# A change to a kernel

A Trainium2 kernel in raw Bass. Each change is traced through the code before it is run; then its result is given, and at the end why.

## The inputs

From the reference program:

~~~python
kernel_name = 'mk_xattn_ffn_d1_seqx_r4_693b3c'
~~~

The reference program's inputs, by name, type and shape:

~~~text
x: float32 [8, 512, 256]
ctx_1024: float32 [8, 512, 256]
L0_xattn_Wq: float32 [256, 256]
L0_xattn_Wkv: float32 [256, 512]
L0_xattn_Wout: float32 [256, 256]
L0_xattn_bout: float32 [256]
L0_ffn_q_node_w: float32 [15, 256]
L0_ffn_q_node_b: float32 [15]
L0_ffn_q_w1: float32 [16, 256, 64]
L0_ffn_q_b1: float32 [16, 64]
L0_ffn_q_w2: float32 [16, 64, 256]
L0_ffn_q_b2: float32 [16, 256]
L0_ffn_k_node_w: float32 [15, 256]
L0_ffn_k_node_b: float32 [15]
L0_ffn_k_w1: float32 [16, 256, 64]
L0_ffn_k_b1: float32 [16, 64]
L0_ffn_k_w2: float32 [16, 64, 256]
L0_ffn_k_b2: float32 [16, 256]
L0_ffn_v_node_w: float32 [15, 256]
L0_ffn_v_node_b: float32 [15]
L0_ffn_v_w1: float32 [16, 256, 64]
L0_ffn_v_b1: float32 [16, 64]
L0_ffn_v_w2: float32 [16, 64, 256]
L0_ffn_v_b2: float32 [16, 256]
~~~

## The kernel

This version passes the check below. Parts that the changes do not touch are left out, as marked.

~~~python
from contextlib import ExitStack
import concourse.bass as bass
from concourse import mybir
F32 = mybir.dt.float32
F32R = mybir.dt.float32r
I32, U32 = mybir.dt.int32, mybir.dt.uint32
BF16 = mybir.dt.bfloat16
ALU = mybir.AluOpType
ACT = mybir.ActivationFunctionType
AX = mybir.AxisListType
P = 128
B, N, D = 8, 512, 256
H = 16
DH = D // H
HG = 4
G = H // HG
T = N // P
KC = D // P
J = 2 * N
JT = J // P
LEAVES, LEAF_W, NODES = 16, 64, 15
BR = 3
# ... lines 23 to 29 left out
BW = D + LEAF_W
W1, W2 = LEAVES * KC * LEAF_W, LEAVES * D
NR = 16
PARTS = 3
# ... lines 34 to 40 left out
UNITS = G * JT
STILES = H * T
LEAD = 28
S_PER_UNIT = (3, 2, 2, 2, 2, 2, 1, 1)
TAIL = STILES - G * sum(S_PER_UNIT)
STACK = 2 * len(PAIRS)
M_AT = 4
FRONT = [("cT",), ("xT",), ("q",), ("k", 0), ("k", 1)]
# ... lines 49 to 52 left out
def row_tiles(n, count, more):
    tiles = [divmod(m, STILES) for m in range(n, n + count)]
    return [(k, m) for k, m in tiles if k == 0 or more]
def unit_tiles(u, more):
    return row_tiles(LEAD + sum(S_PER_UNIT) * (u // JT) + sum(S_PER_UNIT[:u % JT]), S_PER_UNIT[u % JT], more)
def tail_tile(part):
    return divmod(STILES + LEAD - TAIL + part, STILES)
class Route:
    def __init__(self, stats, norm, yT, node, one, rank, start, page, pos, scatters):
# ... lines 62 to 71 stand in the diff
        s = [("s",) + n for n in unit_tiles(u, more)]
        keys += s[:1]
        if u % JT == 1 and u > JT:
            keys += [("oT", u // JT - 1)]
        keys += s[1:]
        if more and u in FRONT_AT:
            keys += [FRONT_AT[u]]
        if where in ROUTES:
            keys += ROUTES[where].d.get(u, [])
    if not more:
        return keys + [("oT", G - 1), ("dT",), ("out", 0), ("out", 1)]
    s = [("s",) + tail_tile(n) for n in range(TAIL)]
    return keys + [("oT", G - 1)] + s[:2] + [("dT",)] + s[2:] + [("out", 0), ("out", 1)]
V_KEYS = [("v", n) for n in range(len(V_TILES))]
def uses_a(more, where):
    keys = []
    for u in range(UNITS):
        if u + 1 < UNITS or more:
            keys += [("e", (u + 1) % UNITS, h) for h in range(HG)]
        if u % JT == M_AT and (u // JT + 1 < G or more):
            keys += [("m", (u // JT + 1) % G)]
        if where in ROUTES:
            keys += ROUTES[where].a.get(u, [])
    return keys + (V_KEYS if more else [])
def route_uses(table):
    return [key for u in sorted(table) for key in table[u]]
def chain_steps(where):
# ... lines 99 to 105 left out
    more, steps = where in ("first", "batch"), []
    for u in range(UNITS):
        here = unit_tiles(u, more)
# ... lines 109 to 114 left out
        if more and u == STATS_AT:
            steps += [("ln", 0), ("ln", 1)]
    steps += [("oT", G - 1)]
    if more:
# ... lines 119 to 121 left out
class Order:
    def __init__(self, before, first, batch, last, tail):
        self.per, self.number, self.start = len(batch), {}, {}
        at = 0
        for where, keys, b, times in (("before", before, 0, 1), ("first", first, 0, 1), ("batch", batch, 1, B - 2),
                                      ("last", last, B - 1, 1), ("tail", tail, B, 1)):
# ... lines 128 to 133 left out
    def begin(self, at):
        return at[1] * self.per + self.start[at[0]]
class Ring(Order):
# ... lines 137 to 141 left out
    def wait_free(self, engine, at, key, emptied, source=None):
# ... lines 143 to 145 left out
        elif at[0] != "before" or number[key] >= self.slots:
            engine.wait_ge(emptied, self.count(at, key) - self.slots)
RING_D = Ring(2, FRONT + [("s", 0, n) for n in range(LEAD)], uses_d(True, "first"), uses_d(True, "batch"),
              uses_d(False, "last"), route_uses(ROUTES["tail"].d))
RING_A = Ring(3, V_KEYS + [("m", 0)] + [("e", 0, h) for h in range(HG)], uses_a(True, "first"), uses_a(True, "batch"),
              uses_a(False, "last"), route_uses(ROUTES["tail"].a))
CHAIN = Order(*(chain_steps(where) for where in ("before", "first", "batch", "last")), [])
ROUTE_LINKS = ["stats", "aggregate", "scan", "carry", "counts", "tiles", "step", "grown", "pages", "offset", "first", "end",
               "page"]
def program(nc, x, ctx, wq, wkv, wout, bout, c_ident, c_mask, c_leaf, c_path, c_part, c_node, c_gate, c_bias, w1_tables,
            w2_tables, out):
    keep = ExitStack()
    with keep:
        def sem(name):
            return keep.enter_context(nc.semaphore(name))
# ... lines 161 to 172 left out
        work = sb("work", [P, 6656])
        y1 = sb("y1", [P, T, D])
        biases = sb("biases", [P, BR, BW], BF16)
        leaf_c = sb("leaf_c", [LR * BR, 2 * LR * BR + BR * NR * PARTS + BR + 1 + TILES + NR * BR])
        pages = sb("pages", [LR * BR, NR * BR])
        d_full, d_done = sem("d_full"), sem("d_done")
        a_full, a_done = sem("a_full"), sem("a_done")
        x_loaded, ctx_loaded = sem("x_loaded"), sem("ctx_loaded")
        wq_loaded, wkv_loaded, wout_loaded = sem("wq_loaded"), sem("wkv_loaded"), sem("wout_loaded")
        ident_loaded, const_loaded, zeros_set = sem("ident_loaded"), sem("const_loaded"), sem("zeros_set")
        route_loaded, route_set, node_loaded = sem("route_loaded"), sem("route_set"), sem("node_loaded")
# ... lines 184 to 189 stand in the diff
        pool_setup, dve_setup, cleared = sem("pool_setup"), sem("dve_setup"), sem("cleared")
        ones_set = sem("ones_set")
        w_high, w_split = sem("w_high"), sem("w_split")
        var1, rstd1_done, xn_done = sem("var1"), sem("rstd1_done"), sem("xn_done")
        residual_loaded, res_done = sem("residual_loaded"), sem("res_done")
        c_high, x_high, heads_high = sem("c_high"), sem("x_high"), sem("heads_high")
        part1_done, part2_done, parts_done = sem("part1_done"), sem("part2_done"), sem("parts_done")
        stacked = [sem(f"stacked{g}") for g in range(G)]
        max_split, mrow_stacked = sem("max_split"), sem("mrow_stacked")
        masked, pv_done, pv_copied = sem("masked"), sem("pv_done"), sem("pv_copied")
        x1_stored = sem("x1_stored")
        chain = sem("chain")
# ... lines 202 to 207 left out
        def flat(array):
            return array.rearrange("p a b -> p (a b)")
        def both(array, *index):
            return tuple(array[(slice(None), part) + index] for part in (0, 1))
        def product(pe, dst, pairs, first=True, last=True):
            passes = [(w[i], m[j]) for w, m in pairs for i, j in ((1, 0), (0, 1), (0, 0))]
            for n, (w, m) in enumerate(passes):
                mm = pe.matmul(dst, w, m, start=first and n == 0, stop=last and n == len(passes) - 1)
# ... lines 216 to 231 left out
        def scatter_rows(pool, b, n):
            r, t = divmod(n, T)
            at = T * (b - 1) + t
            pool.indirect_dma_start(sorted_in, bass.IndirectOffsetOnAxis(ap=place[:, r, at:at + 1], axis=0),
                                    y1[:, t, :], None).then_inc(scattered[r], 16)
# ... lines 237 to 239 left out
        def low_part(dve, low, src, high):
            return dve.tensor_tensor(low, src, high.bitcast(F32), ALU.subtract)
        def statistics(dve, src, var, signal, at, link, name="ln"):
            for t in range(T):
                last = dve.bn_stats(st[:, t, :], src[:, t, :])
            link(at, (name, 0), last)
            dve.memset(carrier_v[:, 0:1], 0.0)
            for t in range(T):
                last = dve.bn_aggr(mv[:, t, :], st[:, t, :])
            link(at, (name, 1), last)
            dve.tensor_scalar(var[:, :], mv[:, :, 1], EPS, None, ALU.add).then_inc(signal, 1)
        def normalise(dve, src, dst, signal):
            for t in range(T):
                last = dve.tensor_scalar(dst[:, t, :], src[:, t, :], mv[:, t, 0:1], rstd[:, t:t + 1],
                                         ALU.subtract, ALU.mult)
            last.then_inc(signal, 1)
        with ExitStack() as es:
# ... lines 257 to 262 left out
            x1s = sb1("x1s", [P, T, D])
# ... lines 264 to 267 left out
            part_c = sb1("part_c", [P, PARTS])
            gates, zero_b = sb1("gates", [NR * BR, N], BF16), sb1("zero_b", [LR * BR, N], BF16)
            onehot_p, rank_p = sb1("onehot", [P, N], BF16), sb1("rank", [P, N])
            shift, position = sb1("shift", [P, N]), sb1("position", [P, N])
            onehot, rank = onehot_p[0:LR * BR, :], rank_p[0:LR * BR, :]
            st2, mv2 = sb1("st2", [P, T, 6]), sb1("mv2", [P, T, 2])
            ve2, rstd2, negmean = sb1("ve2", [P, T]), sb1("rstd2", [P, T]), sb1("negmean", [P, T])
# ... lines 275 to 281 left out
            parts = work[:, 0:4608].bitcast(BF16).rearrange("p (c s n) -> p c s n", c=PARTS, s=3)
            x_in = work[:, 4608:5632].rearrange("p (t d) -> p t d", t=T)
            xn = work[:, 5632:6656].rearrange("p (t d) -> p t d", t=T)
            ctx_in = sb1("ctx_in", [P, T, D])
# ... lines 286 to 289 left out
            o_sb = sb1("o_sb", [P, T, D])
            pv_sb = sb1("pv_sb", [P, N])
            rest = sb1("rest", [P, J])
# ... lines 293 to 303 left out
            rowmax = sb1("rowmax", [P, G, T, HG])
            mx2 = sb1("mx2", [P, G, T, 2, HG], BF16)
            mrow = sb1("mrow", [2 * HG, N], BF16)
            rinv = sb1("rinv", [P, G, T, HG])
# ... lines 308 to 314 stand in the diff
            def d_slot(at, key):
                return ps_d[:, RING_D.slot(at, key), :]
            def a_slot(at, key):
                return ps_a[:, RING_A.slot(at, key), :]
            block = es.enter_context(nc.Block())
            @block.sync
            def _(sp):
                def load(dst, src, signal):
                    sp.dma_start(dst, src).then_inc(signal, 16)
                load(x_in, rows_of(x, 0), x_loaded)
                load(identf[:, :], c_ident, ident_loaded)
                load(ctx_in[:, :, :], rows_of(ctx, 0), ctx_loaded)
                load(maskf, c_mask, const_loaded)
                load(bias[:, :], bout.partition_broadcast(P), const_loaded)
                def clear(n):
# ... lines 330 to 332 left out
                    load(rows.rearrange("(s p) d -> p s d", p=P),
                         zeros[:, :].unsqueeze(1).broadcast_to([P, ZERO_CHUNK, D]), cleared)
                def stack(g, sides="qk"):
                    rows = slice(HG * DH * (g % 2), HG * DH * (g % 2 + 1))
                    heads = slice(HG * g, HG * (g + 1))
                    for n, (qp, kp) in enumerate(PAIRS):
                        terms = slice(DH * n, DH * (n + 1))
                        f = g // 2
                        if "q" in sides:
                            load(qs[terms, heads, :], parts[rows, qp, 0, N * f:N * (f + 1)], stacked[g])
                        if "k" in sides:
                            load(ks[terms, heads, :], parts[rows, kp, 1 + f, :], stacked[g])
                def max_rows(at, g):
                    sp.wait_ge(a_done, RING_A.count(at, ("m", g)))
                    for k in range(2):
                        load(qs[SK + k:SK + k + 1, HG * g:HG * (g + 1), :],
                             mrow[HG * k:HG * (k + 1), :], mrow_stacked)
                def store(at):
                    sp.wait_ge(d_done, RING_D.count(at, ("out", 1)))
                    load(rows_of(x1_dram, at[1]), x1s[:, :, :], x1_stored)
                def load_residual(b):
                    load(res[:, :, :], rows_of(x, b), residual_loaded)
                load_residual(0)
                load(leaf_c[:, :], c_leaf, route_loaded)
                load(path[:, :], c_path, route_loaded)
                load(node[:, :, :], c_node, node_loaded)
                load(nb[:, :], c_gate, node_loaded)
                load(part_c[:, :], c_part, node_loaded)
                sp.wait_ge(parts_done, 1)
                stack(0, "q")
                sp.wait_ge(parts_done, 2)
                stack(0, "k")
                stack(1)
                sp.wait_ge(parts_done, 3)
                stack(2)
                max_rows(("before", 0), 0)
                stack(3)
                sp.wait_ge(zeros_set, 1)
                def batch(at):
                    b = at[1]
                    sp.wait_ge(xn_done, b + 1)
                    load(x_in, rows_of(x, b + 1), x_loaded)
                    clear(4 * b)
                    sp.wait_ge(pv_done, UNITS * b + 1)
                    load(ctx_in[:, :, :], rows_of(ctx, b + 1), ctx_loaded)
                    clear(4 * b + 1)
                    max_rows(at, 1)
                    clear(4 * b + 2)
                    max_rows(at, 2)
                    sp.wait_ge(parts_done, 3 * b + 5)
                    stack(0)
                    clear(4 * b + 3)
                    sp.wait_ge(pv_done, UNITS * b + 2 * JT)
                    stack(1)
                    max_rows(at, 3)
                    sp.wait_ge(pv_done, UNITS * b + 3 * JT)
                    stack(2)
                    max_rows(at, 0)
                    sp.wait_ge(pv_done, UNITS * b + 4 * JT)
                    stack(3)
                    store(at)
                    load_residual(b + 1)
                    if b == 1:
                        load(flat(w2q[:, :, :]), w2_tables[0], w2q_loaded)
                batch(("first", 0))
# ... lines 398 to 410 stand in the diff
            def _(pool):
                pool.memset(half[:, :], -0.5).then_inc(pool_setup, 1)
                pool.wait_ge(pool_setup, 1)
                pool.wait_ge(var1, 1)
# ... lines 415 to 421 left out
                pool.memset(rank_p[:, :], 0.0).then_inc(route_set, 1)
                pool.memset(onehot_p[:, :], 0.0).then_inc(route_set, 1)
                def rstd_1(b):
                    pool.wait_ge(var1, b + 1)
                    pool.tensor_tensor(rstd[:, :], ve[:, :], half[:, :], ALU.pow).then_inc(rstd1_done, 1)
                def residual(b):
                    pool.wait_ge(residual_loaded, 16 * (b + 1))
# ... lines 429 to 437 stand in the diff
                    for t in range(T):
                        last = pool.tensor_scalar(y1[:, t, :], x1s[:, t, :], negmean[:, t:t + 1], rstd2[:, t:t + 1],
                                                  ALU.add, ALU.mult)
                    last.then_inc(y_done, 1)
                def positions(b):
                    pool.wait_ge(page_set, b)
                    pool.tensor_scalar(shift[:, :], rank_p[:, :], tile[:, 12:13], tile[:, 10:11], ALU.is_gt,
                                       ALU.mult).then_inc(p_links, 1)
                    pool.wait_ge(p_links, 2 * b - 1)
                    pool.tensor_tensor(shift[:, :], shift[:, :], rank_p[:, :], ALU.add).then_inc(p_links, 1)
                    pool.wait_ge(p_links, 2 * b)
                    pool.tensor_tensor(position[:, :], shift[:, :], onehot_p[:, :], ALU.mult).then_inc(pos_set, 1)
                def scatter(b, n):
# ... lines 451 to 454 left out
                    scatter_rows(pool, b, n)
                def route(where, b, u):
                    plan = ROUTES[where]
                    if u == plan.norm:
                        normalise_2(b)
                    if u == plan.page:
                        positions(b)
                    for n in plan.scatters.get(u, ()):
                        scatter(b, n)
                def causal(at, u):
                    if u % JT >= T:
                        pool.wait_ge(a_done, RING_A.count(at, ("e", u, HG - 1)))
                        pool.tensor_tensor(carrier_p[:, u:u + 1], half[:, 0:1], half[:, 0:1], ALU.add)
# ... lines 468 to 471 left out
                def third_part(b, n):
                    pool.wait_ge(part2_done, 3 * b + n + 1)
                    pool.tensor_tensor(parts[:, 2, n, :], rest[:, :], parts[:, 1, n, :],
                                       ALU.subtract).then_inc(parts_done, 1)
                for n in range(3):
                    third_part(0, n)
                pool.wait_ge(parts_done, 3)
# ... lines 479 to 481 left out
                def batch(at, routed):
                    b = at[1]
                    for u in range(UNITS):
                        causal(at, u)
                        if u in THIRD_AT:
                            third_part(b + 1, THIRD_AT.index(u))
                        if u == STATS_AT:
                            rstd_1(b + 1)
# ... lines 490 to 496 stand in the diff
                for b in range(1, B - 1):
# ... lines 498 to 510 stand in the diff
            def _(act):
                def high(at, key, dst, signal):
                    act.wait_ge(d_full, RING_D.count(at, key))
                    act.activation(dst, d_slot(at, key), ACT.Copy).then_inc(signal, 1)
                def weight_high(n):
                    raw, split, loaded = weights[n]
                    act.wait_ge(loaded, 16)
                    act.activation(flat(split[:, 0, :, :]), raw, ACT.Copy).then_inc(w_high, 1)
# ... lines 519 to 533 left out
                def front(at, key):
                    if key == ("xT",):
                        high(at, key, flat(xnT[:, 0, :, :]), x_high)
                    elif key == ("cT",):
                        high(at, key, flat(cT[:, 0, :, :]), c_high)
                    else:
                        high(at, key, parts[:, 0, FRONT.index(key) - 2, :], part1_done)
# ... lines 541 to 551 left out
                def route(at, u):
                    for key in ROUTES[at[0]].a.get(u, []):
# ... lines 554 to 557 left out
                def attention(at, more, routed):
                    b = at[1]
                    for u in range(UNITS):
                        if u + 1 < UNITS or more:
                            exps(at, u + 1)
                        if u % JT == M_AT and (u // JT + 1 < G or more):
                            g = u // JT + 1
                            max_row(at, g % G, G * b + g)
                        if more and u in FRONT_AT:
                            front(at, FRONT_AT[u])
                        if u % JT == JT - 1:
                            g = u // JT
                            act.wait_ge(pv_done, UNITS * b + u + 1)
                            if g > 0:
                                act.wait_ge(d_full, RING_D.count(at, ("oT", g - 1)))
                            act.activation(pv_sb[:, :], ps_o[:, :], ACT.Copy).then_inc(pv_copied, 1)
# ... lines 574 to 601 left out
                attention(("last", B - 1), False, True)
                for u in range(UNITS):
                    route(("tail", B), u)
            @block.vector
            def _(dve):
# ... lines 607 to 609 left out
                def take(at, key):
                    dve.wait_ge(d_full, RING_D.count(at, key))
                    return d_slot(at, key)
                def done(at, key):
                    dve.wait_ge(d_done, RING_D.count(at, key))
                def weight_low(n):
                    raw, split, loaded = weights[n]
                    dve.wait_ge(w_high, n + 1)
                    low_part(dve, flat(split[:, 1, :, :]), raw, flat(split[:, 0, :, :])).then_inc(w_split, 1)
# ... lines 619 to 624 left out
                def row_max(at, tile):
# ... lines 626 to 628 left out
                    dve.tensor_reduce(rowmax[:, h // HG, t, h % HG:h % HG + 1], s[:, 0:N + P * (t + 1)], AX.X,
                                      ALU.max, negate=True).then_inc(d_done, 1)
                    if n % (HG * T) == HG * T - 1:
                        g = h // HG
                        done(at, ("s", later, n))
                        link(at, ("mx", later, g), dve.tensor_copy(mx2[:, g, :, 0, :], rowmax[:, g, :, :]))
                        dve.tensor_tensor(mx2[:, g, :, 1, :], rowmax[:, g, :, :], mx2[:, g, :, 0, :],
                                          ALU.subtract).then_inc(max_split, 1)
                def normalise_heads(at, g):
                    s = take(at, ("oT", g))[:, 0:N].rearrange("p (t h c) -> p t h c", t=T, h=HG)
                    link(at, ("oT", g), dve.reciprocal(rinv[:, g, :, :], s[:, :, :, DH]))
                    dst = o_sb[:, :, HG * DH * g:HG * DH * (g + 1)].rearrange("p t (h c) -> p t h c", h=HG)
                    dve.tensor_tensor(dst, s[:, :, :, 0:DH],
                                      rinv[:, g, :, :].unsqueeze(3).broadcast_to([P, T, HG, DH]),
                                      ALU.mult).then_inc(d_done, 1)
                def low(at, key, split, signal, value):
                    s = take(at, key)
                    dve.wait_ge(signal, value)
                    low_part(dve, flat(split[:, 1, :, :]), s, flat(split[:, 0, :, :])).then_inc(d_done, 1)
                def front(at, key, b):
                    if key == ("xT",):
                        low(at, key, xnT, x_high, b + 1)
                    elif key == ("cT",):
                        low(at, key, cT, c_high, b + 1)
                    else:
                        s, n = take(at, key), FRONT.index(key) - 2
                        dve.wait_ge(part1_done, 3 * b + n + 1)
                        if n > 0:
                            dve.wait_ge(parts_done, 3 * b + n)
                        dve.tensor_tensor(rest[:, :], s, parts[:, 0, n, :], ALU.subtract).then_inc(d_done, 1)
                        done(at, key)
# ... lines 660 to 676 stand in the diff
                                      ALU.is_ge).then_inc(d_done, 1)
                def ranks(at, b):
                    dve.wait_ge(a_done, RING_A.count(at, ("one",)))
                    rlink(b, "scan", dve.tensor_tensor_scan(rank, onehot, zero_b[:, :], base, ALU.add, ALU.add))
                    rlink(b, "carry", dve.tensor_tensor(carry, rank[:, N - 1:N], first, ALU.subtract))
                    rlink(b, "counts", dve.tensor_scalar(fewer[:, :], steps_c, carry, None, ALU.is_lt))
                    rlink(b, "tiles", dve.tensor_reduce(has, fewer[:, :], AX.X, ALU.add))
                    dve.tensor_tensor(new, has, had, ALU.subtract).then_inc(new_set, 1)
                def starts(at):
                    s = take(at, ("start",))
                    dve.tensor_copy(start, s[0:LR * BR, 0:1]).then_inc(d_done, 1)
                def pages_of(at, b):
                    done(at, ("start",))
                    dve.wait_ge(new_set, b)
                    dve.scalar_tensor_tensor(out=thresh, in0=had, scalar=float(P), in1=first, op0=ALU.mult, op1=ALU.add)
                    dve.tensor_tensor(end, start, new, ALU.add)
# ... lines 693 to 698 stand in the diff
                                             op0=ALU.is_lt, op1=ALU.mult)
                    rlink(b, "pages", dve.tensor_tensor(grown, many, step, ALU.mult))
                    rlink(b, "offset", dve.tensor_tensor(offset, offset, grown, ALU.add))
                    rlink(b, "first", dve.scalar_tensor_tensor(out=first, in0=offset, scalar=float(P), in1=first_c, op0=ALU.mult,
                                                               op1=ALU.add))
                    dve.tensor_tensor(base, carry, first, ALU.add)
                    rlink(b, "end", dve.tensor_copy(had, has))
                    rlink(b, "page", dve.tensor_tensor(pages[:, :], pages[:, :], inside[:, :], ALU.add))
                def places(at, b):
                    s = take(at, ("pos",))[:, 0:T * LR * BR].rearrange("p (t r l) -> p t r l", t=T, r=BR)
                    dve.tensor_reduce(place_f[:, :, :].rearrange("p r t -> p t r"), s, AX.X, ALU.add).then_inc(d_done, 1)
                    done(at, ("pos",))
                    dve.tensor_copy(place[:, :, T * (b - 1):T * b], place_f[:, :, :]).then_inc(place_set, 1)
                def route(at, u):
# ... lines 713 to 718 stand in the diff
                        elif key == ("start",):
                            starts(at)
                        elif key[0] == "pos":
                            places(at, b)
                    if u == plan.rank:
# ... lines 724 to 732 stand in the diff
                        if u % JT == 1 and u > JT:
                            normalise_heads(at, u // JT - 1)
                        for tile in here[1:]:
                            row_max(at, tile)
                        if more and u in FRONT_AT:
                            front(at, FRONT_AT[u], b + 1)
                        if more and u == STATS_AT:
                            stats_1(at, b + 1)
                        if more and u == NORM_AT:
# ... lines 742 to 744 left out
                    normalise_heads(at, G - 1)
                    if more:
# ... lines 747 to 749 left out
                    if more:
                        row_max(at, tail_tile(2))
                        row_max(at, tail_tile(3))
                    dve.wait_ge(res_done, b + 1)
                    if at[0] != "first":
                        dve.wait_ge(y_done, b)
                        dve.wait_ge(x1_stored, 16 * b)
                    for c in range(2):
# ... lines 758 to 763 stand in the diff
                normalise_1(0)
                weight_low(0)
                weight_low(1)
                front(at0, ("cT",), 0)
                front(at0, ("xT",), 0)
# ... lines 769 to 780 left out
                dve.wait_ge(node_loaded, 16 * 3)
                dve.tensor_copy(path_b[:, :], path[:, :]).then_inc(dve_setup, 1)
                dve.tensor_copy(first, first_c).then_inc(dve_setup, 1)
                dve.tensor_copy(base, first_c).then_inc(dve_setup, 1)
                attention(("first", 0), True, False)
# ... lines 786 to 806 stand in the diff
            def _(pe):
                def open_d(at, key, source=None):
                    RING_D.wait_free(pe, at, key, d_done, source)
                    return d_slot(at, key)
# ... lines 811 to 831 left out
                def key_scores(at, u, heads):
                    if u % JT == 0 and heads[0] == 0:
                        pe.wait_ge(mrow_stacked, 32 * (G * at[1] + u // JT + 1))
# ... lines 835 to 841 left out
                def weigh(at, u):
# ... lines 843 to 845 left out
                    if jt == 0 and g > 0:
                        pe.wait_ge(pv_copied, G * b + g)
                    if u == 0:
                        pe.wait_ge(a_done, RING_A.begin(at))
                    elif jt < T:
                        pe.wait_ge(a_done, RING_A.count(at, ("e", u, HG - 1)))
                    else:
                        pe.wait_ge(masked, G * T * b + T * g + jt - T + 1)
# ... lines 854 to 857 left out
                def turn_heads(at, g):
                    pe.wait_ge(pv_copied, G * at[1] + g + 1)
                    s = open_d(at, ("oT", g))
                    for t in range(T):
                        mm = pe.transpose(s[:, tiles(t)], pv_sb[:, tiles(t)], identf[:, :])
                    mm.then_inc(d_full, 1)
                def front(at, key, b):
# ... lines 865 to 867 left out
                    elif key == ("cT",):
                        pe.wait_ge(ctx_loaded, 16 * (b + 1))
                        mm = turn_rows(pe, open_d(at, key), ctx_in)
                    elif key == ("q",):
                        if at[0] != "before":
                            pe.wait_ge(stacked[G - 1], 16 * STACK * b)
# ... lines 874 to 883 left out
                def values(at, n):
                    s = open_a(at, ("v", n))
                    for i, tile in enumerate(V_TILES[n]):
                        src = (cT, xnT)[tile // T]
                        mm = product(pe, s[:, D * i:D * (i + 1)],
                                     [(both(src, k, tiles(tile % T)), both(wkv_sb, k, slice(D, 2 * D)))
# ... lines 890 to 898 stand in the diff
                    s = open_d(at, ("node",))
                    pe.wait_ge(a_done, RING_A.count(at, ("yT", KC - 1)))
                    for k in range(KC):
                        mm = pe.matmul(s[0:NR * BR, 0:N], node[:, k, :], yT_f[:, k, :], start=(k == 0), stop=(k == KC - 1))
                    mm.then_inc(d_full, 1)
                def choose(at):
                    s = open_a(at, ("one",))
                    pe.wait_ge(d_done, RING_D.count(at, ("node",)))
# ... lines 907 to 912 left out
                def turn_positions(at, b):
                    s = open_d(at, ("pos",))
                    pe.wait_ge(pos_set, b)
                    for t in range(T):
                        mm = pe.transpose(s[:, LR * BR * t:LR * BR * (t + 1)], position[0:LR * BR, tiles(t)],
                                          identf[0:LR * BR, 0:LR * BR])
                    mm.then_inc(d_full, 1)
                def route(at, u):
                    b, plan = at[1], ROUTES[at[0]]
                    for key in plan.a.get(u, []):
# ... lines 923 to 926 left out
                    for key in plan.d.get(u, []):
                        if key == ("node",):
                            decide(at)
                        elif key == ("start",):
# ... lines 931 to 936 left out
                def attention(at, more, routed):
                    b = at[1]
                    for u in range(UNITS):
                        tiles_here = unit_tiles(u, more)
                        for k in range(2):
                            if k == 1 and u - 1 in FRONT_AT:
                                weigh(at, u)
                            if u + 1 < UNITS or more:
# ... lines 945 to 951 left out
                        if u % JT == M_AT and (u // JT + 1 < G or more):
                            g = u // JT + 1
                            turn_max(at, g % G, G * b + g + 1)
# ... lines 955 to 963 left out
                    turn_heads(at, G - 1)
                    if more:
# ... lines 966 to 968 left out
                    turn_rows(pe, open_d(at, ("dT",), ("oT", G - 1)), o_sb).then_inc(d_full, 1)
                    if more:
# ... lines 971 to 1008 left out
                for b in range(1, B - 1):
                    attention(("batch", b), True, True)
                attention(("last", B - 1), False, True)
                for u, count in enumerate((0, 0, 32, 5, 4, 0, 14, 0, 24)):
                    keep_warm(count)
                    route(("tail", B), u)
                keep_warm(36)
        with ExitStack() as es:
            def sb2(name, shape, dt=F32):
                return es.enter_context(nc.sbuf_tensor(name, shape, dt))
# ... lines 1019 to 1024 stand in the diff
            b1 = sb2("b1", [P, (ALL_SLOTS + 1) // 2])
            leaf_of = sb2("leaf_of", [1, BR, NR * BR], I32)
            w1s = sb2("w1s", [P, DEEP, 2, KC, LEAF_W])
            w2s = sb2("w2s", [P, DEEP, 2, D])
# ... lines 1029 to 1059 left out
            def _(sp):
                def load_pair(p):
                    if p in (0, SLOTS // 2, SLOTS):
                        r = p // (SLOTS // 2)
                        sp.wait_ge(scattered[r], 16 * T * B)
                    if p >= LOADS:
                        sp.wait_ge(t_full, p - LOADS + 1)
                    n = len(members(p))
                    sp.dma_start(y_in[:, p % LOADS, 0:n, :], pair_rows(sorted_in, p)).then_inc(in_loaded[p % LOADS], 16)
                def store_pair(p):
                    sp.wait_ge(o_done, p + 1)
                    n = len(members(p))
                    sp.dma_start(pair_rows(sorted_out, p), o_out[:, p % OUTS, 0:n, :]).then_inc(out_stored[p % OUTS], 16)
                for p in range(LOADS):
                    load_pair(p)
                load_table(sp, flat(w2[1][:, :, :]), w2_tables[1], w2k_loaded)
                load_table(sp, flat(w2[2][:, :, :]), w2_tables[2], w2v_loaded)
# ... lines 1077 to 1081 left out
                for n in range(OUTS):
                    sp.wait_ge(out_stored[n], 16 * len(range(n, PAIRS2, OUTS)))
            @block.gpsimd
            def _(pool):
# ... lines 1086 to 1088 left out
                for p in range(PAIRS2):
                    for a in members(p):
# ... lines 1091 to 1094 left out
                            pool.wait_ge(w2v_loaded, 16)
                        leaf = pool.value_load(leaf_of[0:1, r, s:s + 1], min_val=0, max_val=LEAVES - 1)
                        if p >= DEEP and a == 0:
                            pool.wait_ge(l2_full, p - DEEP + 1)
                        pool.tensor_copy(w1s[:, p % DEEP, a, :, :].rearrange("p k h -> p (k h)"),
# ... lines 1100 to 1107 stand in the diff
                    n = len(members(p))
                    act.wait_ge(t_full, p + 1)
                    if p >= YT:
                        act.wait_ge(l1_full, p - YT + 1)
                    act.activation(yT[:, p % YT, 0:n, :, :].rearrange("p a k n -> p (a k n)"),
# ... lines 1113 to 1127 left out
            def _(dve):
                dve.wait_ge(leaf_full, 1)
                dve.tensor_copy(flat(leaf_of[:, :, :]), ps[0:1, 7, 0:BR * NR * BR]).then_inc(leaf_set, 1)
                dve.wait_ge(spread_full, 1)
                for a in range(2):
                    dve.tensor_copy(flat(chosen[bias_rows(a), :, :]), ps[bias_rows(a), 6, 0:BR * NR * BR]).then_inc(chosen_set, 1)
# ... lines 1134 to 1146 left out
            def _(pe):
# ... lines 1148 to 1157 left out
                for r in range(BR):
                    for a in range(2):
                        mm = pe.matmul(ps[half(a), 5, SLOTS * r:SLOTS * (r + 1)], biases[bias_rows(0), r, D:BW],
# ... lines 1161 to 1200 left out
        with ExitStack() as es:
# ... lines 1202 to 1220 left out
            sum_done, y_full, y_done = sem3("sum_done"), sem3("y3_full"), sem3("y3_done")
# ... lines 1222 to 1237 left out
            def _(sp):
                def load(b):
                    sp.dma_start(res[:, b % 2, :, :], rows_of(x1_dram, b)).then_inc(res_loaded[b % 2], 16)
                load(0)
                load(1)
                for b in range(B):
                    sp.wait_ge(y_done, T * (b + 1))
                    sp.dma_start(rows_of(out, b), res[:, b % 2, :, :]).then_inc(out_stored[b % 2], 16)
                    if b + 2 < B:
                        sp.wait_ge(out_stored[b % 2], 16 * (b // 2 + 1))
                        load(b + 2)
                for k in range(2):
                    sp.wait_ge(out_stored[k], 16 * (B // 2))
# ... lines 1251 to 1292 left out
            def _(dve):
# ... lines 1294 to 1299 left out
                def maxima(b, t):
# ... lines 1301 to 1306 left out
                    dve.tensor_scalar(nmaxs[:, b % 2, t:t + 1], nmax[:, b % 2, t:t + 1], SCALE2, None,
                                      ALU.mult).then_inc(x_max, 1)
                for n in range(4):
                    turned(0, n)
                for b in range(B):
# ... lines 1312 to 1323 left out
                    for t in range(T):
                        dve.wait_ge(y_full, T * b + t + 1)
                        dve.scalar_tensor_tensor(out=res[:, b % 2, t, :], in0=y_slot(b, t), scalar=rs2[:, b % 2, t:t + 1],
                                                 in1=res[:, b % 2, t, :], op0=ALU.mult, op1=ALU.add).then_inc(y_done, 1)
            @block.tensor
            def _(pe):
# ... lines 1330 to 1353 left out
                def weigh(b, t):
                    if T * b + t >= 2:
                        pe.wait_ge(y_done, T * b + t - 1)
# ... lines 1357 to 1372 left out
def constants():
# ... lines 1374 to 1397 left out
    part = np.zeros((P, PARTS), np.float32)
# ... lines 1399 to 1443 left out
~~~

## The check

Each version is built for the chip and then run in the instruction-level simulator with its race detector on. The run must end, and the outputs must be finite and agree with the reference within bounds. A version can fail by a data race, a semaphore race, a deadlock, NaN or inf, wrong values, a read of memory that it has not written, or a refusal by the build. The simulator fills memory that was never written with NaN and refuses most reads of bytes that still belong to an earlier tile. The race detector takes semaphore waits and drains, with what follows from them, as order. Queue order serves between TensorE's matmuls and transposes, except in the row-tile case below; on another engine it does not order a compute instruction's write after an earlier compute instruction's read, whatever the distance. It also counts as data races, when nothing orders them, two engines on one PSUM bank and 32-partition quadrant, reads included; two matmuls from different row tiles of one tiling mode into one bank and quadrant; and two Pool instructions in which different Q7 cores both read or both write the same 16 partitions, the cores being counted from each operand's start partition. A wait on an engine's compute instruction covers its earlier compute instructions. Most reads of SBUF or PSUM bytes last written under another tensor's name are refused, padding included.

## Change 1, to the kernel above

~~~diff
--- before.py
+++ after.py
@@ -62,10 +62,13 @@
         self.stats, self.norm, self.rank, self.page, self.scatters = stats, norm, rank, page, scatters
         self.a = {yT: [("yT", k) for k in range(KC)], one: [("one",)]}
         self.d = {node: [("node",)], start: [("start",)], pos: [("pos",)]}
-ROUTES = {"batch": Route(12, 16, 17, 18, 19, 20, 22, 23, 27, {}),
-          "last": Route(6, 8, 9, 10, 11, 12, 13, 16, 18, {19: (0, 1), 24: (2, 3, 4), 25: (5, 6, 7), 26: (8, 9), 27: (10, 11)}),
+ROUTES = {"batch": Route(14, 16, 18, 19, 20, 21, 22, 23, 27, {}),
+          "last": Route(7, 9, 10, 11, 12, 13, 14, 16, 18,
+                        {19: (0, 1), 20: (2,), 21: (3,), 22: (4,), 23: (5,), 24: (6, 7), 25: (8, 9), 26: (10,), 27: (11,)}),
           "tail": Route(0, 1, 2, 3, 4, 5, 6, 7, 8, {})}
-LATE = {0: (0, 1, 2), 1: (3, 4, 5), 2: (6, 7, 8), 3: (9, 10, 11)}
+LATE = {"batch": {0: (0, 1), 1: (2, 3), 2: (4, 5), 3: (6,), 8: (7, 8), 9: (9,), 11: (10, 11)},
+        "last": {0: (0, 1), 1: (2, 3), 2: (4, 5), 3: (6,), 4: (7,), 5: (8,), 6: (9,), 7: (10, 11)}}
+BIAS_AT = (24, 25, 26, 27)
 def uses_d(more, where):
     keys = []
     for u in range(UNITS):
@@ -184,6 +187,7 @@
         w1_loaded, bias_loaded, bias_split = sem("w1_loaded"), sem("bias_loaded"), sem("bias_split")
         page_set, shifted, p_links = sem("page_set"), sem("shifted"), sem("p_links")
         y_var, y_rstd, y_done, links = sem("y_var"), sem("y_rstd"), sem("y_done"), sem("links")
+        y_tail, q_links = sem("y_tail"), sem("q_links")
         new_set, pos_set, place_set = sem("new_set"), sem("pos_set"), sem("place_set")
         scattered = [sem(f"scattered{r}") for r in "qkv"]
         w2q_loaded = sem("w2q_loaded")
@@ -308,7 +312,7 @@
             carrier_p = sb1("carrier_p", [P, UNITS])
             bias_raw, bias_rem = rest[:, 0:BR * BW], flat(ctx_in[:, :, :])[:, 0:BR * BW]
             bias_p = [part.bitcast(BF16)[:, 0:BR * BW] for part in
-                      (flat(o_sb[:, :, :])[:, 0:N], flat(o_sb[:, :, :])[:, N:2 * N], pv_sb[:, :])]
+                      (flat(ctx_in[:, :, :])[:, N:2 * N], rest[:, N:2 * N], rest[:, 0:N])]
             raw_q, raw_kv, raw_out = shared[:, 0:512], shared[:, 512:1536], shared[:, 1536:2048]
             maskf = shared[:, 6016:6144]
             weights = [(raw_q, wq_sb, wq_loaded), (raw_kv, wkv_sb, wkv_loaded), (raw_out, wout_sb, wout_loaded)]
@@ -398,13 +402,14 @@
                 for b in range(1, B - 1):
                     batch(("batch", b))
                 at = ("last", B - 1)
-                for g in range(1, G):
+                max_rows(at, 1)
+                sp.wait_ge(parts_done, 3 * B)
+                load(bias_raw, c_bias, bias_loaded)
+                for g in range(2, G):
                     max_rows(at, g)
                 for g in range(G):
                     sp.wait_ge(stacked[g], 16 * STACK * B)
                 load(work[:, 0:BR * W1], w1_tables, w1_loaded)
-                sp.wait_ge(parts_done, 3 * B)
-                load(bias_raw, c_bias, bias_loaded)
                 store(at)
                 sp.wait_ge(x1_stored, 16 * B)
             @block.gpsimd
@@ -429,9 +434,11 @@
                     for t in range(T):
                         last = pool.tensor_tensor(res[:, t, :], res[:, t, :], bias[:, :], ALU.add)
                     last.then_inc(res_done, 1)
-                def normalise_2(b):
+                def inverse_2(b):
                     pool.wait_ge(y_var, b)
                     pool.tensor_tensor(rstd2[:, :], ve2[:, :], half[:, :], ALU.pow).then_inc(y_rstd, 1)
+                def normalise_2(b):
+                    inverse_2(b)
                     pool.wait_ge(y_rstd, b)
                     for r in range(BR if b > 1 else 0):
                         pool.wait_ge(scattered[r], 16 * T * (b - 1))
@@ -490,7 +497,7 @@
                         if u == 2 * JT + 1:
                             residual(b)
                         if routed:
-                            for n in LATE.get(u, ()) if b > 1 else ():
+                            for n in LATE["batch"].get(u, ()) if b > 1 else ():
                                 scatter(b - 1, n)
                             route("batch", b, u)
                 batch(("first", 0), False)
@@ -498,13 +505,12 @@
                     batch(("batch", b), True)
                 for u in range(UNITS):
                     causal(("last", B - 1), u)
-                    for n in LATE.get(u, ()):
+                    for n in LATE["last"].get(u, ()):
                         scatter(B - 2, n)
                     if u == 2 * JT + 1:
                         residual(B - 1)
                     route("last", B - 1, u)
-                normalise_2(B)
-                positions(B)
+                inverse_2(B)
                 for n in range(T):
                     scatter(B, n)
             @block.scalar
@@ -660,17 +666,36 @@
                         dve.tensor_copy(parts[:, 1, n, :], rest[:, :]).then_inc(part2_done, 1)
                 def rlink(b, name, ins):
                     ins.then_inc(links, 1)
+                    rlinked(b, name)
+                def rlinked(b, name):
                     dve.wait_ge(links, len(ROUTE_LINKS) * (b - 1) + ROUTE_LINKS.index(name) + 1)
                 def stats_2(at, b):
-                    dve.wait_ge(d_done, RING_D.begin(at))
-                    for t in range(T):
-                        last = dve.bn_stats(st2[:, t, :], x1s[:, t, :])
-                    rlink(b, "stats", last)
+                    if at[0] != "tail":
+                        dve.wait_ge(d_done, RING_D.begin(at))
+                        for t in range(T):
+                            last = dve.bn_stats(st2[:, t, :], x1s[:, t, :])
+                        last.then_inc(links, 1)
+                    rlinked(b, "stats")
                     for t in range(T):
                         last = dve.bn_aggr(mv2[:, t, :], st2[:, t, :])
                     rlink(b, "aggregate", last)
                     dve.tensor_scalar(negmean[:, :], mv2[:, :, 0], -1.0, None, ALU.mult)
                     dve.tensor_scalar(ve2[:, :], mv2[:, :, 1], EPS, None, ALU.add).then_inc(y_var, 1)
+                def normalise_tail():
+                    dve.wait_ge(y_rstd, B)
+                    for r in range(BR):
+                        dve.wait_ge(scattered[r], 16 * T * (B - 1))
+                    for t in range(T):
+                        dve.tensor_scalar(y1[:, t, :], x1s[:, t, :], negmean[:, t:t + 1], rstd2[:, t:t + 1],
+                                          ALU.add, ALU.mult).then_inc(y_tail, 1)
+                def positions_tail(b):
+                    dve.wait_ge(page_set, b)
+                    dve.tensor_scalar(shift[:, :], rank_p[:, :], tile[:, 12:13], tile[:, 10:11], ALU.is_gt,
+                                      ALU.mult).then_inc(q_links, 1)
+                    dve.wait_ge(q_links, 1)
+                    dve.tensor_tensor(shift[:, :], shift[:, :], rank_p[:, :], ALU.add).then_inc(q_links, 1)
+                    dve.wait_ge(q_links, 2)
+                    dve.tensor_tensor(position[:, :], shift[:, :], onehot_p[:, :], ALU.mult).then_inc(pos_set, 1)
                 def decisions(at):
                     s = take(at, ("node",))
                     dve.tensor_scalar(gates[:, :], s[0:NR * BR, 0:N], nb[:, 0:1], 0.0, ALU.add,
@@ -693,6 +718,8 @@
                     rlink(b, "step", dve.scalar_tensor_tensor(out=step, in0=start, scalar=had, in1=offset,
                                                               op0=ALU.subtract, op1=ALU.subtract))
                     dve.tensor_scalar(step_p, step, float(P), None, ALU.mult).then_inc(page_set, 1)
+                    if b == B:
+                        positions_tail(b)
                     dve.tensor_scalar(many, new, 0.0, None, ALU.is_gt)
                     rlink(b, "grown", dve.tensor_scalar(inside[:, :], slots_c, start, None, ALU.is_ge))
                     dve.scalar_tensor_tensor(out=inside[:, :], in0=slots_c, scalar=end, in1=inside[:, :],
@@ -713,6 +740,8 @@
                     b, plan = at[1], ROUTES[at[0]]
                     if u == plan.stats:
                         stats_2(at, b)
+                    if u == plan.norm and b == B:
+                        normalise_tail()
                     for key in plan.d.get(u, []):
                         if key == ("node",):
                             decisions(at)
@@ -724,9 +753,31 @@
                         ranks(at, b)
                     if u == plan.page:
                         pages_of(at, b)
+                def split_bias(part):
+                    if part == 0:
+                        dve.wait_ge(bias_loaded, 16)
+                        dve.tensor_copy(bias_p[0], bias_raw).then_inc(bias_split, 1)
+                        dve.wait_ge(bias_split, 1)
+                        dve.tensor_tensor(bias_rem, bias_raw, bias_p[0], ALU.subtract).then_inc(bias_split, 1)
+                    elif part == 1:
+                        dve.wait_ge(bias_split, 2)
+                        dve.tensor_copy(bias_p[1], bias_rem).then_inc(bias_split, 1)
+                        dve.wait_ge(bias_split, 3)
+                        dve.tensor_tensor(bias_p[2], bias_rem, bias_p[1], ALU.subtract).then_inc(bias_split, 1)
+                    elif part == 2:
+                        dve.tensor_scalar(bias_p[0], bias_p[0], part_c[:, 0:1], None, ALU.mult).then_inc(bias_split, 1)
+                        dve.wait_ge(bias_split, 5)
+                        dve.scalar_tensor_tensor(out=bias_p[1], in0=bias_p[1], scalar=part_c[:, 1:2], in1=bias_p[0],
+                                                 op0=ALU.mult, op1=ALU.add).then_inc(bias_split, 1)
+                    else:
+                        dve.wait_ge(bias_split, 6)
+                        dve.scalar_tensor_tensor(out=flat(biases[:, :, :]), in0=bias_p[2], scalar=part_c[:, 2:3],
+                                                 in1=bias_p[1], op0=ALU.mult, op1=ALU.add).then_inc(bias_split, 1)
                 def attention(at, more, routed):
                     b = at[1]
                     for u in range(UNITS):
+                        if not more and u in BIAS_AT:
+                            split_bias(BIAS_AT.index(u))
                         here = unit_tiles(u, more)
                         for tile in here[:1]:
                             row_max(at, tile)
@@ -758,6 +809,12 @@
                         s = take(at, ("out", c)).rearrange("p (t d) -> p t d", d=D)[:, 0:2, :]
                         two = slice(2 * c, 2 * c + 2)
                         dve.tensor_tensor(x1s[:, two, :], res[:, two, :], s, ALU.add).then_inc(d_done, 1)
+                        if not more:
+                            done(at, ("out", c))
+                            for t in range(2 * c, 2 * c + 2):
+                                last = dve.bn_stats(st2[:, t, :], x1s[:, t, :])
+                    if not more:
+                        last.then_inc(links, 1)
                 at0 = ("before", 0)
                 dve.memset(ps_o[:, :], 0.0).then_inc(dve_setup, 1)
                 stats_1(at0, 0)
@@ -786,21 +843,6 @@
                 for b in range(1, B - 1):
                     attention(("batch", b), True, True)
                 attention(("last", B - 1), False, True)
-                dve.wait_ge(bias_loaded, 16)
-                dve.tensor_copy(bias_p[0], bias_raw).then_inc(bias_split, 1)
-                dve.wait_ge(bias_split, 1)
-                dve.tensor_tensor(bias_rem, bias_raw, bias_p[0], ALU.subtract).then_inc(bias_split, 1)
-                dve.wait_ge(bias_split, 2)
-                dve.tensor_copy(bias_p[1], bias_rem).then_inc(bias_split, 1)
-                dve.wait_ge(bias_split, 3)
-                dve.tensor_tensor(bias_p[2], bias_rem, bias_p[1], ALU.subtract).then_inc(bias_split, 1)
-                dve.tensor_scalar(bias_p[0], bias_p[0], part_c[:, 0:1], None, ALU.mult).then_inc(bias_split, 1)
-                dve.wait_ge(bias_split, 5)
-                dve.scalar_tensor_tensor(out=bias_p[1], in0=bias_p[1], scalar=part_c[:, 1:2], in1=bias_p[0], op0=ALU.mult,
-                                         op1=ALU.add).then_inc(bias_split, 1)
-                dve.wait_ge(bias_split, 6)
-                dve.scalar_tensor_tensor(out=flat(biases[:, :, :]), in0=bias_p[2], scalar=part_c[:, 2:3], in1=bias_p[1],
-                                         op0=ALU.mult, op1=ALU.add).then_inc(bias_split, 1)
                 for u in range(UNITS):
                     route(("tail", B), u)
             @block.tensor
@@ -890,9 +932,12 @@
                                       for k in range(KC)])
                     mm.then_inc(a_full, 1)
                 def turn_2(at, b, k):
-                    pe.wait_ge(y_done, b)
+                    if b < B:
+                        pe.wait_ge(y_done, b)
                     s = open_a(at, ("yT", k))
                     for t in range(T):
+                        if b == B:
+                            pe.wait_ge(y_tail, t + 1)
                         mm = pe.transpose(s[:, tiles(t)], y1[:, t, tiles(k)], identf[:, :])
                     mm.then_inc(a_full, 1)
                 def decide(at):
@@ -1019,6 +1064,7 @@
             def sem2(name):
                 return es.enter_context(nc.semaphore(name))
             DEEP, LOADS, YT, HID, OUTS = 4, 8, 3, 3, 6
+            SCATTER_AT = (4, 7, 10, 13, 17, 21, 25, 29)
             HALF = P // 2
             w2 = [w2q, sb2("w2k", [P, LEAVES, D]), sb2("w2v", [P, LEAVES, D])]
             chosen = sb2("chosen", [P, BR, NR * BR], BF16)
@@ -1100,8 +1146,8 @@
                                          work[:, W1 * r:W1 * (r + 1)][:, bass.ds(leaf * (KC * LEAF_W), KC * LEAF_W)])
                         last = pool.tensor_copy(w2s[:, p % DEEP, a, :], flat(w2[r][:, :, :])[:, bass.ds(leaf * D, D)])
                     last.then_inc(weights_set, 1)
-                    if DEEP <= p < DEEP + (BR - 1) * T:
-                        scatter_rows(pool, B, p - DEEP + T)
+                    if p in SCATTER_AT:
+                        scatter_rows(pool, B, SCATTER_AT.index(p) + T)
             @block.scalar
             def _(act):
                 def turned(p):
~~~

### Trace

1. The diff in order.
 - `ROUTES`, `LATE`, `BIAS_AT`: route units, the units where the Pool queue issues scatters 0..11, and the units of the bias split.
 - New semaphores `y_tail`, `q_links`.
 - `bias_p`: moves from `o_sb`/`pv_sb` to `ctx_in[:, N:2N]`, `rest[:, N:2N]`, `rest[:, 0:N]`.
 - SP: the bias load into `rest` moves ahead of most last-batch loads.
 - Pool: `inverse_2` is split from `normalise_2`; the tail keeps only `inverse_2(B)` and the four scatters.
 - DVE: `stats_2` in the tail skips bn_stats. `normalise_tail`, `positions_tail` and `split_bias` are new, bn_stats follows each last "out", and the old split block goes.
 - PE: `turn_2` waits on `y_tail` for b == B.
 - Phase 2: `SCATTER_AT` replaces the range.

2. Scatter tables. `LATE["batch"]` lists 0..11 in order by u = 11, before norm at 16. `LATE["last"]` ends at u = 7, before norm at 9. `ROUTES["last"]` issues 0,1 / 2 / 3 / 4 / 5 / 6,7 / 8,9 / 10 / 11, which is all twelve, starting at 19 after pos at 18. Each branch still gets T scatters per batch, so `16 * T * (b - 1)` remains reachable.

3. Bias load. `sp.wait_ge(parts_done, 3 * B)`: three before the batches plus three per batch for B-1 batches gives 3B. The third-part instruction is the last reader of `rest`, and the DVE copy read it before raising `part2_done`. Within the batches `front` runs only with `more`, so nothing else writes `rest` in the last batch before the split. The old wait that preceded the load into `work` also stays ahead of it. The load is ordered.

4. Sizes of the split. BW = 256 + 64 = 320, so BR * BW = 960. `bias_raw` is `rest` fp32 columns 0..959. `bias_rem` is `flat(ctx_in)` fp32 columns 0..959. Each `bias_p` has 960 bf16 = 480 fp32 columns: `bias_p[0]` is `ctx_in` columns 512..991, `bias_p[1]` is `rest` 512..991, `bias_p[2]` is `rest` 0..479. `bias_p[0]` and `bias_rem` share `ctx_in` columns 512..959. Is `bias_p[0]` still needed once `bias_rem` is written?

5. Running the split by hand.
 - Part 0 writes `bias_p[0]` (split = 1), then `dve.tensor_tensor(bias_rem, bias_raw, bias_p[0], ALU.subtract)` (split = 2). Output word 512 + m is written when element 512 + m is processed, and it covers bf16 elements 2m and 2m+1. For m ≤ 447 these were already consumed, so in element order the difference is right. Afterwards bf16 elements 0..895 of `bias_p[0]` are the halves of `bias_rem` words 512..959.
 - Part 1 reads `bias_rem` into `bias_p[1]` over the dead `bias_raw` (wait 2), then forms `bias_p[2]` (wait 3). Both are correct.
 - Part 2 does `dve.tensor_scalar(bias_p[0], bias_p[0], part_c[:, 0:1], ...)`. It reads the halves of remainders. No line writes the high part again. The previous placement in `o_sb` had no such overlap.

6. Can part 2's write of `bias_p[0]` race with part 1's last read of `bias_rem`? Part 2 has no `bias_split` 4 wait. Between them at u = 25, `normalise_heads(at, 2)` runs. Its `link` is in left-out lines, so its wait is not visible, but `take` needs `d_full` from PE. With `more` false no row_max remains (28 + 39 = 67 > 63). If `link` waits on its instruction, as its use before a dependent read suggests, that covers part 1. No race can be concluded from printed lines.

7. What do the bad values look like? The fp32 difference of a 24-bit value and its bf16 rounding has at most 15 significant bits, so the low nine mantissa bits are zero. An even bf16 element is word bits 15..0: bit 15 is its sign and bits 14..7 its exponent, of which 8 and 7 are zero. The exponent field therefore takes multiples of 4 up to 252, which is up to about 2^125. The split itself makes no NaN or inf, but about half of the even elements exceed 1 and many exceed 2^64. This assumes full-mantissa nonzero biases. `setup_inputs` is not printed; zero biases would leave all of it zero.

8. Where do they go? `part_c` picks the rows of each part; the final instruction writes `biases`, and `pe.matmul(ps[half(a), 5, ...], biases[..., r, D:BW], ...)` uses them for the hidden bias, columns 0..D for the output bias. Corrupt elements 0..895 span all of branches q and k (0..639) and 256 columns of v. Both q and k rows get entries far above 2^64. Phase 3 forms maxima and a softmax from their products, which pass 2^128 and give inf, then inf minus inf.

9. Tail normalisation. Pool's `inverse_2(B)` needs `y_var` = B from `stats_2` in tail u = 0. `normalise_tail` at u = 1 waits `y_rstd` B and `scattered` 16·T·(B-1), all issued by the last batch's unit 27. `turn_2` waits `y_tail` t + 1, increments 1..4. There is no cycle. `y_done` stops at B-1, and the visible waits ask at most that: `dve.wait_ge(y_done, b)` with b = B-1. Lines 451-454 of `scatter` are left out; whether they wait on `y_done` cannot be seen.

10. The early bn_stats follow `done(at, ("out", c))`, and `last.then_inc(links, 1)` supplies the "stats" count 13(B-1)+1 that the tail's `rlinked` awaits. `st2` was last read by the aggregate of B-1, long awaited by its link.

11. `positions_tail` follows `page_set` = B, with `q_links` 1 then 2 and `pos_set` = B. Its operands are SBUF fp32 and bf16 with [P,1] scalars, legal on DVE. Earlier Pool and PE reads of `shift` and `position` precede `place_set` of B-1 through the `pos` transposes. The scatter that follows `place_set` B comes after DVE's y1 writes, since a wait covers earlier instructions.

12. `SCATTER_AT` has eight entries for n = 4..11: branch k ends at p = 13, v at 29. SP waits for `scattered[r]` only at `p in (0, SLOTS // 2, SLOTS)`. SLOTS is in left-out lines; the 48 columns of `leaf_of` suggest pair 24 and pair 48, loaded once t_full is 17 and 41, so no loop appears.

13. Weighing. The overlap of `bias_p[0]` with `bias_rem` is certain on every schedule and spoils the high part of the leaf biases. With ordinary random biases the reinterpreted low halves are enormous and the later attention should overflow before any output can be compared. Merely finite wrong values are the lesser alternative, and zero biases the way to a pass. The forecast is inf or NaN on the way.

Verdict before the run: it produces NaN or inf (chance of passing: 12 in 100).

### Result

The version produced NaN or inf.

~~~text
NonfiniteError: unnamed has 65536 nonfinite elements, 100%
~~~

## Trying a fix

Step 5 names the fault: `bias_rem` overwrites `bias_p[0]`, so `biases` carries enormous values, likely behind the 65536 nonfinite elements, 100% of an unnamed tensor. The high part needs its own columns; subtracting in place in `rest` frees all of `ctx_in`.

~~~diff
--- before.py
+++ after.py
@@ -311,7 +311,7 @@
             rinv = sb1("rinv", [P, G, T, HG])
             carrier_p = sb1("carrier_p", [P, UNITS])
-            bias_raw, bias_rem = rest[:, 0:BR * BW], flat(ctx_in[:, :, :])[:, 0:BR * BW]
+            bias_raw, bias_rem = rest[:, 0:BR * BW], rest[:, 0:BR * BW]
             bias_p = [part.bitcast(BF16)[:, 0:BR * BW] for part in
-                      (flat(ctx_in[:, :, :])[:, N:2 * N], rest[:, N:2 * N], rest[:, 0:N])]
+                      (flat(ctx_in[:, :, :])[:, 0:N], flat(ctx_in[:, :, :])[:, N:2 * N])] + [bias_rem]
             raw_q, raw_kv, raw_out = shared[:, 0:512], shared[:, 512:1536], shared[:, 1536:2048]
             maskf = shared[:, 6016:6144]
~~~

The two bf16 parts take `ctx_in` columns 0..479 and 512..991; both remainders stay fp32 in `rest` columns 0..959, each subtraction writing exactly its own input. The waits for counts 1, 2, 3, 5 and 6 cover every reuse. The third part is rounded only when `biases` is written, where `part_c` separates the rows. Left are an fp32 operand beside a bf16 one, and a fault elsewhere that the nonfinite values hid; neither looks likely. Chance of passing: 80 in 100.

The patched version passed the check.

The run confirms that the overlap was the fault and that none remains for the simulator; the patched version was not run on a chip. The patch cures it: no write now lands on a bias part that a later instruction still has to read; the third part takes the remainder's columns at the remainder's last use. No wait is added, and the split stays in units 24 to 27. The change's placement of `bias_p[1]` in `rest` is given up, `bias_p[0]` moves to the first columns of `ctx_in`, and the third part stays in `rest`, now as fp32. The two changed assignments were tested together, neither alone.

## Why change 1 failed

The rule comes from the code: bytes may be reused only after their last reader, and part 2 reads `bias_p[0]` again. Before the change, the same split kept `bias_p[0]` in `o_sb`, disjoint from `bias_rem` in `ctx_in`. A chip would be harmed too, since the instructions themselves overwrite live data (not run).

The trace in hindsight. The forecast was right, and by the real cause; steps 4 and 5 decided it. The 67 in step 6 is the first tile of u = 20; at u = 25 it is 28 + 15 * 3 + 3 = 76, so the conclusion that no `row_max` remains holds. The result settles step 7's doubt about zero biases, because zero biases would have stayed finite. The patched version settles steps 9 to 12 for the simulator. Step 6 leaned on the left-out `link`, step 9 on left-out scatter lines, and step 12 guessed SLOTS. Step 8's place of overflow remains likely, not shown. The trace named no second fault.

To carry over. When scratch views are moved onto other buffers, convert every view to one unit and list each view's last reader. Here the subtraction read a bf16 view that lay mostly inside its own fp32 destination and overwrote that part of it, although a later instruction still had to read it.
